# A change to a kernel

A Trainium2 kernel in raw Bass. Each change is traced through the code before it is run; then its result is given, and at the end why.

## The inputs

From the reference program:

~~~python
kernel_name = 'mk_flamingo_gated_d2_seqx_r4_b286a4'
~~~

The reference program's inputs, by name, type and shape:

~~~text
x: float32 [4, 1024, 256]
ctx_1024: float32 [4, 77, 256]
mask_BxS_ff1: float32 [4, 1024]
mask_BxS2_ik0: int32 [4, 77]
g_xattn: float32 [2]
g_ffn: float32 [2]
L0_xattn_Ws: float32 [256, 256]
L0_xattn_W: float32 [256, 256]
L0_xattn_w: float32 [256, 1]
L0_xattn_b: float32 [1, 256]
L0_xattn_Wcw: float32 [1, 256]
L0_xattn_bcw: float32 [1]
L0_xattn_Wcb: float32 [1, 256]
L0_xattn_bcb: float32 [1]
L0_ffn_W: float32 [256, 256]
L0_ffn_b: float32 [256]
L0_ffn_lora_down: float32 [4, 100]
L0_ffn_lora_up: float32 [50, 4]
L0_ffn_down_aux: float32 [100, 256]
L0_ffn_up_aux: float32 [256, 50]
L1_xattn_Wq: float32 [256, 256]
L1_xattn_bq: float32 [256]
L1_xattn_Wk: float32 [256, 256]
L1_xattn_bk: float32 [256]
L1_xattn_Wv: float32 [256, 256]
L1_xattn_bv: float32 [256]
L1_xattn_Wo: float32 [256, 256]
L1_xattn_bo: float32 [256]
L1_ffn_router_w: float32 [16, 256]
L1_ffn_bias: float32 [16]
L1_ffn_gate_w: float32 [16, 256, 256]
L1_ffn_up_w: float32 [16, 256, 256]
L1_ffn_down_w: float32 [16, 256, 256]
L1_ffn_sh_gate_w: float32 [256, 512]
L1_ffn_sh_up_w: float32 [256, 512]
L1_ffn_sh_down_w: float32 [512, 256]
~~~

## The kernel

This version passes the check below. Parts that the changes do not touch are left out, as marked.

~~~python
from contextlib import ExitStack
import numpy as np
import concourse.bass as bass
from concourse import mybir
F32 = mybir.dt.float32
F16 = mybir.dt.float16
I32 = mybir.dt.int32
ALU = mybir.AluOpType
ACT = mybir.ActivationFunctionType
AX = mybir.AxisListType.X
P = 128
D = 256
KC = D // P
B, S, TXT = 4, 1024, 77
TOK = 512
NT = TOK // P
STEPS = B * S // TOK
HALVES = S // TOK
HEADS, DH = 16, 16
HC = P // DH
PAIRS = HC * TXT
PH = PAIRS // 2
PCH = -(-PAIRS // P)
ROWS = [min(P, PAIRS - P * k) for k in range(PCH)]
GRP = -(-TXT // 4)
SL = 4 * GRP
E, NG, EPG, TOPG, TOPK = 16, 4, 4, 2, 4
EX = E + 2
NEG = -1e30
SCALE = 2.5
EPS = 1e-5
HRING = 8
SETS = 2 * GRP
SLOTS = 3 * EX
NORM1, NORM1T, FEAT = 0, 3, 5
PRELUDE = SLOTS - 1 - FEAT
SOFT, FILM, KV, KVN, X1, LN2, LN2T, LIN, LN3, LN3T, QPROJ, PEAK, PEAKT, SCORES, PV, OT, WO, LN4, LN4T, ROUTE = (
    1, 4, 7, 5, 8, 9, 12, 14, 15, 18, 20, 22, 30, (31, 36), (35, 41), 42, 44, 45, 48, 50)
PEAK_SLOTS = [PEAK + u for u in range(NT * KC)]
SCORE_SLOTS = [first + k // 2 for first in SCORES for k in range(PCH)]
BUSY = (LN2T, LN3T, QPROJ, SCORES[0], SCORES[0] + 1, SCORES[0] + 2, SCORES[1], SCORES[1] + 1, OT, LN4T,
        PRELUDE + NORM1T)
TANH_SLOTS = [i for i in range(1, SLOTS - 2) if i not in BUSY]
KV0 = 20
class Step:
    def __init__(self, const, r=None):
        self.const, self.r, self.half = const, r, const % HALVES
    def at(self, per, k):
        return self.const * per + k if self.r is None else self.r * (2 * per) + (self.const * per + k)
    def batch_at(self, per, k):
        return self.batch() * per + k if self.r is None else self.r * per + (self.const // 2 * per + k)
    def batch(self):
        return self.const // 2 if self.r is None else self.r + self.const // 2
    def index(self):
        return self.const if self.r is None else self.r * 2 + self.const
class Chain:
    def __init__(self, eng, sem):
        self.eng, self.sem, self.n, self.per, self.at = eng, sem, 0, None, None
    def begin(self, at):
        self.at, self.n = at, 0
    def end(self):
        assert self.per in (None, self.n)
        self.per = self.n
    def link(self, ins):
        ins.then_inc(self.sem, 1)
        self.n += 1
        self.eng.wait_ge(self.sem, self.at(self.per or 0, self.n))
def build(nc, a, out):
    ctx = ExitStack()
    with ctx:
        ctx.enter_context(nc.allow_non_contiguous_dma(reason="small vectors and matrices, once"))
        def sb(name, shape, dt=F32):
            return ctx.enter_context(nc.sbuf_tensor(name, shape, dt))
        def sem(name):
            return ctx.enter_context(nc.semaphore(name))
        gate_hi, gate_lo, up_hi, up_lo = (sb(n, [P, EX, KC, D], F16) for n in
                                          ("gate_hi", "gate_lo", "up_hi", "up_lo"))
        down_dram = nc.dram_tensor("down_split", [EX, P, 2 * KC * D], F16, kind="Internal").ap()
# ... lines 79 to 96 left out
        gains = sb("gains", [P, 4])
# ... lines 98 to 121 left out
        combine = sb("combine", [P, 2, NT, EX])
        tile3 = sb("tile3", [P, 3, TOK])
        hid_hi, hid_lo = sb("hid_hi", [P, 4, TOK], F16), sb("hid_lo", [P, 4, TOK], F16)
        region = sb("tanh_tiles", [P, HRING * TOK])
        tanh_tiles = region[:, :].rearrange("p (n t) -> p n t", n=HRING)
# ... lines 127 to 135 left out
        lora_dT = work[:, o0 + 100:o0 + 104]
        lora_uT = work[:, o0 + 104:o0 + 154]
        down_aux = work[:, o0 + 154:o0 + 410]
        lora1 = work[:, o0 + 410:o0 + 666]
        lora2 = work[:, o0 + 666:o0 + 922]
# ... lines 141 to 147 left out
        half = PCH * TOK // 2
# ... lines 149 to 153 left out
        rs = work[:, 2048:2048 + 11 * NT * E].rearrange("p (r t e) -> p r t e", r=11, t=NT)
# ... lines 155 to 160 left out
        RING = len(stage)
        down_tmp = [(hid_hi, hid_lo, n) for n in range(4)]
        psF = ctx.enter_context(nc.psum_tensor("psF", [P, 3, 512], F32))
        psG = ctx.enter_context(nc.psum_tensor("psG", [P, 2, 512], F32))
        psU = ctx.enter_context(nc.psum_tensor("psU", [P, 2, 512], F32))
        psY = ctx.enter_context(nc.psum_tensor("psY", [P, 2, D], F32))
        RHO = 2
# ... lines 168 to 177 left out
        setup_pe, setup_dve, setup_act, setup_chain, pool_chain = (
            sem(n) for n in ("setup_pe", "setup_dve", "setup_act", "setup_chain", "pool_chain"))
# ... lines 180 to 182 left out
        feat_ready = sem("feat_ready")
# ... lines 184 to 189 left out
        h_ready = sem("h_ready")
        rho_part = sem("rho_part")
# ... lines 192 to 197 left out
        peakT_ps, peakT_ready = sem("peakT_ps"), sem("peakT_ready")
        sc_ps, p_ready, p_hi_ready, p_lo_ready = (
            sem(n) for n in ("sc_ps", "p_ready", "p_hi_ready", "p_lo_ready"))
        pv_ps, o_ready = sem("pv_ps"), sem("o_ready")
        wo_ps = sem("wo_ps")
        logit_ps, score_ready = sem("logit_ps"), sem("score_ready")
        front_chain = sem("front_chain")
        gu_ps, tanh_done, v_done, g_done, ghi_done, glo_done = (
            sem(n) for n in ("gu_ps", "tanh_done", "v_done", "g_done", "ghi_done", "glo_done"))
        y_ps, y_used = sem("y_ps"), sem("y_used")
        down_loaded = [sem(f"down_loaded{n}") for n in range(3)]
        HID = 2 * EX
        xv = a["x"].rearrange("b (h t p) d -> (b h) p t d", h=HALVES, p=P)
        ov = out.rearrange("b (h t p) d -> (b h) p t d", h=HALVES, p=P)
        def w256(w):
            return w.rearrange("(k p) n -> p k n", p=P)
        def expert(e, what):
            if e < E:
                return w256(a[f"L1_ffn_{what}_w"][e])
            s = e - E
            if what == "down":
                return w256(a["L1_ffn_sh_down_w"][s * D:(s + 1) * D, :])
            return w256(a[f"L1_ffn_sh_{what}_w"][:, s * D:(s + 1) * D])
        staged = [(e, what) for e in range(EX) for what in ("gate", "up", "down")]
        def run(eng, prelude, slot):
            def side_by_side(sc, mi, ex):
                for i in range(SLOTS):
                    slot(i, sc, mi, ex)
                    if prelude and sc and i >= PRELUDE and not (sc.const == STEPS - 1 and sc.r is None):
                        prelude(i - PRELUDE, Step(sc.const + 1, sc.r))
            if prelude:
                for j in range(FEAT + 1):
                    prelude(j, Step(0))
            side_by_side(Step(0), None, None)
            side_by_side(Step(1), Step(0), None)
            side_by_side(Step(2), Step(1), Step(0))
            with eng.Fori(0, STEPS // 2 - 2) as r:
                side_by_side(Step(3, r), Step(2, r), Step(1, r))
                side_by_side(Step(4, r), Step(3, r), Step(2, r))
            side_by_side(Step(STEPS - 1), Step(STEPS - 2), Step(STEPS - 3))
            side_by_side(None, Step(STEPS - 1), Step(STEPS - 2))
            side_by_side(None, None, Step(STEPS - 1))
        def earlier(ex, e):
            if e >= 0:
                return ex, e
            return (Step(ex.const - 1, ex.r), e + EX) if ex.const else None
        def halves_at(ex, i):
            e, k = i // 3, i % 3
            if k == 0:
                return None
            due = earlier(ex, e - 3 + k)
            return (*due, 2 - k) if due else None
        last_halves = [(EX - 2, 1), (EX - 1, 0), (EX - 1, 1)]
        def kv_stage(i, sc, st):
            if st is None:
                return (sc, i - KV0) if sc and sc.const == 0 else (None, 0)
            return (st, i - KV) if st.half == 0 and st.const else (None, 0)
        def kv_parts(n):
            if n < 4:
                c, cut = n // 2, slice(n % 2 * PH, (n % 2 + 1) * PH)
                return K_lo[:, c, cut], K_hi[:, c, cut], kv32[:, n % 2, 0:PH]
            m, rows = n - 4, ROWS[n - 4]
            return (V_lo[0:rows, m], V_hi[0:rows, m, :, 0:P],
                    kv32[0:rows, n % 2, 0:D].rearrange("p (c d) -> p c d", c=KC))
        block = ctx.enter_context(nc.Block())
        @block.sync
        def _(sp):
            def load_x(st):
                if st.const:
                    sp.wait_ge(xn_ready, st.at(3, -2))
                sp.dma_start(xin[:, :, :], xv[st.index()]).then_inc(x_loaded, 16)
            def load_scan(st):
                if st.const:
                    sp.wait_ge(xn_scan, st.at(1, 0))
                sp.dma_start(xscan[:, :, :], xv[st.index()]).then_inc(xscan_loaded, 16)
            load_scan(Step(0))
            sp.dma_start(ctx_rows[0:TXT], a["ctx_1024"].rearrange("b t d -> t b d")).then_inc(text_loaded, 16)
# ... lines 275 to 286 left out
            sp.dma_start(up_rows, a["L0_ffn_up_aux"].rearrange("(c p) u -> p c u", p=P)).then_inc(lora_loaded, 16)
            sp.dma_start(lora_dT[0:100], a["L0_ffn_lora_down"].rearrange("r d -> d r")).then_inc(lora_loaded, 16)
            sp.dma_start(lora_uT[0:4], a["L0_ffn_lora_up"].rearrange("u r -> r u")).then_inc(lora_loaded, 16)
            sp.dma_start(down_aux[0:100], a["L0_ffn_down_aux"]).then_inc(lora_loaded, 16)
            sp.dma_start(rw_rows[0:E], a["L1_ffn_router_w"].rearrange("e (k p) -> e k p", k=KC)).then_inc(lora_loaded, 16)
# ... lines 292 to 312 left out
            def load_down(st, e):
                if e < 3:
                    if st.const:
                        sp.wait_ge(y_ps, st.at(HID, 2 * (e - 3) + 2))
                else:
                    sp.wait_ge(y_ps, st.at(HID, 2 * (e - 3) + 2))
                sp.dma_start(down[:, e % 3].rearrange("p a b c -> p (a b c)"), down_dram[e]).then_inc(down_loaded[e % 3], 16)
# ... lines 320 to 346 left out
        def _(pool):
# ... lines 348 to 376 left out
            pool.memset(peakT[:, :], 0.0).then_inc(consts, 1)
            def slot(i, sc, st, ex):
                if ex and i % 3 > 0:
                    q = 2 * (i // 3) + i % 3 - 1
                    pool.wait_ge(ghi_done, ex.at(HID, q + 1))
                    if q >= 4 or ex.const:
                        pool.wait_ge(y_ps, ex.at(HID, 2 * (q // 2) - 2))
                    pool.tensor_tensor(hid_lo[:, q % 4], tile3[:, q % 3], hid_hi[:, q % 4], ALU.subtract).then_inc(glo_done, 1)
                kst, k0 = kv_stage(i, sc, st)
                if kst and 0 <= k0 < KVN:
                    for n in range(2 * k0, min(2 * (k0 + 1), 9)):
                        pool.wait_ge(kv_hi, kst.batch_at(9, n + 1))
                        lo, hi, src = kv_parts(n)
                        pool.tensor_tensor(lo, src, hi, ALU.subtract).then_inc(kv_lo, 1)
                if st is None:
                    return
                for m in range(2 * PCH):
                    if i == SCORE_SLOTS[m]:
                        k, rows = m % PCH, ROWS[m % PCH]
                        pool.wait_ge(p_hi_ready, st.at(2 * PCH, m + 1))
                        pool.tensor_tensor(p_lo[0:rows, k], p32[0:rows, m % 2], p_hi[0:rows, k], ALU.subtract).then_inc(p_lo_ready, 1)
            run(pool, None, slot)
        @block.tensor
        def _(pe):
            def product(out_, terms):
                for n, (lh, ll, rh, rl) in enumerate(terms):
                    pe.matmul(out_, lh, rh, start=n == 0, stop=False)
                    pe.matmul(out_, lh, rl, start=False, stop=False)
                    last = pe.matmul(out_, ll, rh, start=False, stop=n == len(terms) - 1)
                return last
            def turn(out_, in_, rows=P):
                return pe.transpose(out_, in_, ident[0:rows, 0:rows])
            pe.wait_ge(consts, 1)
            pe.wait_ge(text_loaded, 64)
            for b in range(B):
                for k in range(KC):
                    last = turn(psG[:, k, b * TXT:(b + 1) * TXT], ctx_rows[0:TXT, b, k * P:(k + 1) * P], TXT)
            last.then_inc(setup_pe, 1)
            pe.wait_ge(setup_dve, 1)
            for c in range(KC):
                for k in range(KC):
                    last = pe.matmul(psU[:, c, 0:B * TXT], Ws[:, k, c * P:(c + 1) * P], ctxT[:, k, :],
                                     start=k == 0, stop=k == KC - 1)
            last.then_inc(setup_pe, 1)
            def setup_rest():
                pe.wait_ge(wc_loaded, 80)
                for n in range(2):
                    for k in range(KC):
                        last = pe.matmul(psG[:, n, 0:B * TXT], wc_cols[:, n, k:k + 1].to_broadcast([P, P]), ctxT[:, k, :],
                                         start=k == 0, stop=k == KC - 1)
                last.then_inc(setup_pe, 1)
                pe.wait_ge(lora_loaded, 80)
                for c in range(2):
                    pe.transpose(psY[0:50, 0, c * P:(c + 1) * P], up_rows[:, c, :], ident[:, :])
                for k in range(KC):
                    turn(psY[:, 1, 128 + k * E:128 + (k + 1) * E], rw_rows[0:E, k, :], E)
                pe.matmul(psF[0:4, 2, 0:D], lora_dT[0:100, :], down_aux[0:100, :], start=True, stop=True).then_inc(setup_pe, 1)
                pe.wait_ge(setup_dve, 4)
                pe.matmul(psF[0:50, 2, 0:D], lora_uT[0:4, 0:50], lora1[0:4, :], start=True, stop=True).then_inc(setup_pe, 1)
                pe.wait_ge(setup_dve, 5)
                pe.wait_ge(small_loaded[1], 16)
                wnat = small_stage[1].rearrange("p (o d) -> p o d", o=2)
                for k in range(KC):
                    pe.matmul(psU[:, k, 0:D], lora2[0:50, k * P:(k + 1) * P], up_auxT[0:50, :], start=True, stop=False)
                    for o in range(2):
                        last = pe.matmul(psU[:, k, o * P:(o + 1) * P], wnat[:, o, k * P:(k + 1) * P], ident[:, :],
                                         start=False, stop=o == 1)
                last.then_inc(setup_pe, 1)
            def gate_up(ex, q):
                e, f = q // 2, q % 2
                if q == 0:
                    pe.wait_ge(lo_ready, ex.at(8, 8))
                if ex.const == 0 and f == 0:
                    pe.wait_ge(split_done, 3 * e + 2)
                if q >= 2 or ex.const:
                    pe.wait_ge(g_done, ex.at(HID, q - 1))
                for ps, wh, wl in ((psG, gate_hi, gate_lo), (psU, up_hi, up_lo)):
                    last = product(ps[:, f], [(wh[:, e, k, f * P:(f + 1) * P], wl[:, e, k, f * P:(f + 1) * P],
                                               eT_hi[:, ex.half, k], eT_lo[:, ex.half, k]) for k in range(KC)])
                last.then_inc(gu_ps, 1)
            def down_half(ex, e, hf):
                if hf == 0:
                    pe.wait_ge(glo_done, ex.at(HID, 2 * e + 2))
                    pe.wait_ge(down_loaded[e % 3], ex.at(6 * 16, 16 * (e // 3 + 1)))
                if 2 * e + hf or ex.const:
                    pe.wait_ge(y_used, ex.at(HID, 2 * e + hf))
                for t in (2 * hf, 2 * hf + 1):
                    last = product(psY[:, t % 2], [(hid_hi[:, (2 * e + f) % 4, t * P:(t + 1) * P],
                                                    hid_lo[:, (2 * e + f) % 4, t * P:(t + 1) * P],
                                                    down[:, e % 3, 0, f], down[:, e % 3, 1, f]) for f in range(2)])
                last.then_inc(y_ps, 1)
            def transpose_x(done):
                for c in range(KC):
                    for t in range(NT):
                        last = turn(psF[:, c, t * P:(t + 1) * P], xn[:, t, c * P:(c + 1) * P])
                    last.then_inc(done, 1)
            def rho_set(st, g, c):
                js = range(min(4, TXT - 4 * g))
                pe.wait_ge(h_ready, st.at(2 * TXT, 8 * g + (c + 1) * len(js)))
                for j in js:
                    n = 8 * g + c * len(js) + j
                    last = pe.matmul(psF[32 * j:32 * j + 32, RHO, :], wslide[:, c, 31 - g:63 - g], tanh_tiles[:, n % HRING],
                                     start=g == 0 and c == 0, stop=c == 1 and 4 * (g + 1) + j >= TXT)
                last.then_inc(rho_part, 1)
            def prelude(j, st):
                if j == NORM1T:
                    pe.wait_ge(xn_scan, st.at(1, 1))
                    if st.const == 1:
                        pe.wait_ge(kv_hi, 9)
                    if st.const >= 2:
                        pe.wait_ge(score_ready, st.at(1, -1))
                    transpose_x(xT_scan)
                if j == FEAT:
                    if st.const == 0:
                        pe.wait_ge(setup_dve, 3)
                    pe.wait_ge(lo_scan, st.at(2, 2))
                    for c in range(KC):
                        last = product(psF[:, c], [(W0h[:, k, c * P:(c + 1) * P], W0l[:, k, c * P:(c + 1) * P],
                                                    xT_hi[:, k], xT_lo[:, k]) for k in range(KC)])
                    last.then_inc(feat_ps, 1)
            def scan(i, st):
                for s in range(SETS):
                    if i == TANH_SLOTS[s] + 1:
                        if s == 0:
                            if st.const == 0:
                                pe.wait_ge(consts, 2)
                            else:
                                pe.wait_ge(rhoT_ready, st.at(1, 0))
                        rho_set(st, s // 2, s % 2)
            def slot(i, sc, st, ex):
                if sc and sc.const == 0 and i == 0:
                    setup_rest()
                if ex:
                    k = i % 3
                    due = halves_at(ex, i)
                    if due:
                        down_half(*due)
                    if k < 2:
                        gate_up(ex, 2 * (i // 3) + k)
                if sc:
                    scan(i, sc)
                kst, k0 = kv_stage(i, sc, st)
                if kst and 0 <= k0 < KVN:
                    if k0 == 0:
                        pe.wait_ge(ctx8_ready, kst.batch_at(1, 1))
                        if kst.const:
                            pe.wait_ge(sm_sub, kst.at(1, 1))
                        else:
                            pe.wait_ge(feat_ready, 2)
                    flat_hi = ctx8_hi.rearrange("p k h t -> p k (h t)")
                    flat_lo = ctx8_lo.rearrange("p k h t -> p k (h t)")
# ... lines 528 to 544 left out
                if i == SOFT:
                    pe.wait_ge(rhoT_ready, st.at(1, 1))
                    if st.const < STEPS - 1:
                        pe.wait_ge(feat_ready, st.at(2, 4))
                    else:
                        pe.wait_ge(score_ready, st.at(1, 0))
# ... lines 551 to 594 left out
                for m in range(2 * PCH):
                    if i == SCORE_SLOTS[m]:
# ... lines 597 to 608 left out
                        pe.matmul(dst, head_sel[:, c].rearrange("p h t -> p (h t)")[:, cut], peakT[:, :],
                                  start=False, stop=True).then_inc(sc_ps, 1)
                if i in PV:
                    c = PV.index(i)
# ... lines 613 to 649 left out
        def _(act):
            def high_half(dst, ready, per, n, st, done):
                for c in range(KC):
                    act.wait_ge(ready, st.at(per, 2 * n + c + 1))
                    act.copy(dst[:, c], psF[:, c]).then_inc(done, 1)
            def prelude(j, st):
                if j == NORM1T:
                    high_half(xT_hi, xT_scan, 2, 0, st, hi_scan)
            def scan(i, st):
                for s in range(SETS):
                    if i == TANH_SLOTS[s]:
                        g, c = s // 2, s % 2
                        if s == 0:
                            act.wait_ge(feat_ready, st.at(2, 2))
                            if st.const == 0:
                                act.wait_ge(rows_loaded, 128)
                                act.activation(gains[:, :], gains[:, :], ACT.Tanh).then_inc(setup_act, 1)
                        js = range(min(4, TXT - 4 * g))
                        if s >= 2:
                            act.wait_ge(rho_part, st.at(SETS, s - 1))
                        for j in js:
                            n = 8 * g + c * len(js) + j
                            act.activation(tanh_tiles[:, n % HRING], feat[:, c], ACT.Tanh,
                                           bias=text_now[:, c, 4 * g + j:4 * g + j + 1]).then_inc(h_ready, 1)
            def slot(i, sc, st, ex):
                if sc:
                    scan(i, sc)
                if ex:
                    if i % 3 > 0:
                        q = 2 * (i // 3) + i % 3 - 1
                        act.wait_ge(g_done, ex.at(HID, q + 1))
                        if q >= 4 or ex.const:
                            act.wait_ge(y_ps, ex.at(HID, 2 * (q // 2) - 2))
                        else:
                            act.wait_ge(down_stored[q], 32 * len(range(q, EX, 4)))
                        act.copy(hid_hi[:, q % 4], tile3[:, q % 3]).then_inc(ghi_done, 1)
                    if i % 3 < 2:
                        q = 2 * (i // 3) + i % 3
                        act.wait_ge(gu_ps, ex.at(HID, q + 1))
                        if q >= 3 or ex.const:
                            act.wait_ge(glo_done, ex.at(HID, q - 2))
                        else:
                            act.wait_ge(split_done, len(staged))
                        act.activation(tile3[:, q % 3], psG[:, q % 2], ACT.Tanh, scale=0.5).then_inc(tanh_done, 1)
                if st is None:
                    return
                if i == SOFT + 1:
                    act.wait_ge(sm_sub, st.at(1, 1))
                    act.activation(sm[:, 2], sm[:, 1], ACT.Exp).then_inc(sm_exp, 1)
                if i == FILM:
                    act.wait_ge(film_in, st.at(1, 1))
                    for n in range(2):
                        last = act.activation(film[:, n], film[:, n], ACT.Tanh, bias=bc_row[:, n:n + 1])
                    last.then_inc(film_ready, 1)
                if i == LN2T:
                    high_half(xT_hi, xT_ps, 8, 0, st, hi_ready)
                if i == LN3T:
                    high_half(xT_hi, xT_ps, 8, 1, st, hi_ready)
                if i == QPROJ:
                    for c in range(KC):
                        act.wait_ge(q32_ready, st.at(2, c + 1))
                        act.copy(qT_hi[:, c], xn_t[:, c]).then_inc(q_hi, 1)
                if i == PEAKT:
                    act.wait_ge(peakT_ps, st.at(1, 1))
                    act.mul(peakT[0:32, :], psF[0:32, 0], -1.0).then_inc(peakT_ready, 1)
                for m in range(2 * PCH):
                    if i == SCORE_SLOTS[m]:
                        k, rows = m % PCH, ROWS[m % PCH]
                        act.wait_ge(sc_ps, st.at(2 * PCH, m + 1))
                        if m >= 2:
                            act.wait_ge(p_lo_ready, st.at(2 * PCH, m - 1))
                        act.activation(p32[0:rows, m % 2], psF[0:rows, k % 2], ACT.Exp).then_inc(p_ready, 1)
                if i == OT:
                    high_half(xT_hi, xT_ps, 8, 2, st, hi_ready)
                if i == LN4T:
                    if st.const >= 2:
                        act.wait_ge(gu_ps, st.at(HID, -HID))
                    high_half(eT_hi[:, st.half], xT_ps, 8, 3, st, hi_ready)
                if i == ROUTE:
                    act.wait_ge(logit_ps, st.at(1, 1))
                    act.activation(rs[:, 0], psF[:, 0, 0:NT * E].rearrange("p (t e) -> p t e", t=NT), ACT.Tanh,
                                   scale=0.5).then_inc(score_ready, 1)
            run(act, prelude, slot)
        @block.vector
        def _(dve):
            su = Chain(dve, setup_chain)
            su.begin(lambda per, k: k)
            fr = Chain(dve, front_chain)
            sn = Chain(dve, scan_chain)
            kv = Chain(dve, kv_chain)
            def split(ch, hi, lo, src):
                ch.link(dve.tensor_copy(hi, src))
                return dve.tensor_tensor(lo, src, hi, ALU.subtract)
            su.link(dve.memset(coef_w[:, :, :], 0.0))
            su.link(dve.memset(coef_b[:, :, :], 0.0))
            su.link(dve.memset(text_mask[:, :, :], -3e38))
            def setup_text():
                dve.wait_ge(setup_pe, 1)
                su.link(dve.tensor_copy(ctxT, psG[:, :, 0:B * TXT]))
                split(su, ctxT_hi[:, :, :], ctxT_lo[:, :, :], ctxT).then_inc(setup_dve, 1)
                dve.wait_ge(setup_pe, 2)
                dve.wait_ge(text_loaded, 64)
                for c in range(KC):
                    last = dve.tensor_scalar(text_bias[:, c, :], psU[:, c, 0:B * TXT], bcol[:, c:c + 1], None, ALU.add)
                last.then_inc(setup_dve, 1)
                dve.wait_ge(small_loaded[0], 16)
                split(su, W0h[:, :, :], W0l[:, :, :], small_stage[0].rearrange("p (k d) -> p k d", k=KC)).then_inc(setup_dve, 1)
            def setup_rest():
                def by_slot(dst, src, op):
                    whole = TXT // 4
                    d = dst.rearrange("p (j i) -> p i j", j=4)
                    op(d[:, 0:whole, :], src[:, 0:4 * whole].rearrange("p (i j) -> p i j", j=4))
                    su.link(op(d[:, whole, 0:TXT - 4 * whole], src[:, 4 * whole:TXT]))
                dve.wait_ge(setup_pe, 3)
                dve.wait_ge(wc_loaded, 80)
                for b in range(B):
                    for n, dst in enumerate((coef_w, coef_b)):
                        by_slot(dst[:, b], psG[:, n, b * TXT:(b + 1) * TXT], lambda d, s: dve.tensor_copy(d, s))
                    by_slot(text_mask[:, b], mask_int[:, b],
                            lambda d, s: dve.tensor_scalar(d, s, 1.0, -NEG, ALU.subtract, ALU.mult))
                dve.wait_ge(setup_pe, 4)
                dve.tensor_copy(up_auxT[0:50, :], psY[0:50, 0, :])
                split(su, RWh[:, :, :], RWl[:, :, :], psY[:, 1, 128:128 + KC * E].rearrange("p (k e) -> p k e", k=KC))
                dve.tensor_copy(lora1[0:4, :], psF[0:4, 2, 0:D]).then_inc(setup_dve, 1)
                dve.wait_ge(setup_pe, 5)
                dve.tensor_copy(lora2[0:50, :], psF[0:50, 2, 0:D]).then_inc(setup_dve, 1)
                for n, (hi, lo) in ((2, (Wkh, Wkl)), (3, (Wvh, Wvl)), (4, (Wqh, Wql)), (5, (Woh, Wol))):
                    dve.wait_ge(small_loaded[n], 16)
                    split(su, hi[:, :, :], lo[:, :, :], small_stage[n].rearrange("p (k d) -> p k d", k=KC))
                dve.wait_ge(setup_pe, 6)
                split(su, W1h[:, :, :], W1l[:, :, :], psU[:, :, 0:D]).then_inc(setup_dve, 1)
                dve.wait_ge(setup_act, 1)
                dve.wait_ge(rows_loaded, 128)
                dve.tensor_scalar(b1_row[:, :], b1_row[:, :], gains[:, 2:3], None, ALU.mult)
                dve.tensor_scalar(bo_row[:, :], bo_row[:, :], gains[:, 1:2], None, ALU.mult)
                dve.tensor_scalar(bq[:, :], bq[:, :], float(DH) ** -0.5, None, ALU.mult)
                su.link(dve.memset(combine[:, :, :, E:EX], 0.5))
                su.link(dve.tensor_scalar(combine[:, :, :, E:EX], combine[:, :, :, E:EX], gains[:, 3:4], None, ALU.mult))
                dve.wait_ge(consts, 9)
            def split_expert(n):
                e, what = staged[n]
                dve.wait_ge(stage_loaded[n % RING], 16 * (n // RING + 1))
                if what == "down":
                    if e >= 4:
                        dve.wait_ge(down_stored[e % 4], 32 * (e // 4))
                    hi, lo, src = hid_hi[:, e % 4], hid_lo[:, e % 4], stage[n % RING]
                else:
                    hi, lo = (gate_hi, gate_lo) if what == "gate" else (up_hi, up_lo)
                    hi, lo, src = hi[:, e], lo[:, e], stage[n % RING].rearrange("p (k d) -> p k d", k=KC)
                split(su, hi, lo, src).then_inc(split_done, 1)
# ... lines 800 to 812 left out
            def inverse_root(ch, rstd):
                ch.link(dve.tensor_scalar(rstd.bitcast(I32), veps[:, :].bitcast(I32), -0.5, 1597463007.0,
                                          ALU.mult, ALU.add))
                for _ in range(3):
                    ch.link(dve.tensor_tensor(nwt[:, :], rstd, rstd, ALU.mult))
                    ch.link(dve.scalar_tensor_tensor(out=nwt[:, :], in0=nwt[:, :], scalar=-0.5, in1=veps[:, :],
                                                     op0=ALU.mult, op1=ALU.mult))
                    ch.link(dve.scalar_tensor_tensor(out=rstd, in0=nwt[:, :], scalar=1.5, in1=rstd,
                                                     op0=ALU.add, op1=ALU.mult))
            def normalise(ch, src, norm, done):
                inverse_root(ch, norm[:, 1])
                for t in range(NT):
                    last = dve.tensor_scalar(xn[:, t, :], src[:, t, :], norm[:, 0, t:t + 1], norm[:, 1, t:t + 1],
                                             ALU.subtract, ALU.mult)
                last.then_inc(done, 1)
            def low_half(hi, lo, ready, per, n, st, done):
                for c in range(KC):
                    dve.wait_ge(ready, st.at(per, 2 * n + c + 1))
                    dve.tensor_tensor(lo[:, c], psF[:, c], hi[:, c], ALU.subtract).then_inc(done, 1)
            def compare(v, n, a_, b_):
                mine = v.unsqueeze(3).to_broadcast([P, NT, n, n])
                theirs = v.unsqueeze(2).to_broadcast([P, NT, n, n])
                low = lower[:, 0:n, 0:n].unsqueeze(1).to_broadcast([P, NT, n, n])
                dve.tensor_tensor(a_, theirs, mine, ALU.is_gt)
                fr.link(dve.tensor_tensor(b_, theirs, mine, ALU.is_equal))
                fr.link(dve.tensor_tensor(b_, b_, low, ALU.mult))
            def count(dst, a_, b_):
                fr.link(dve.tensor_tensor(a_, a_, b_, ALU.add))
                fr.link(dve.tensor_reduce(dst, a_, AX, ALU.add))
            def route(part, st):
                score, biased = rs[:, 1], rs[:, 2]
                by = biased.rearrange("p t (g n) -> p t g n", g=NG)
                if part == 0:
                    dve.wait_ge(score_ready, st.at(1, 1))
                    fr.link(dve.tensor_scalar(score, rs[:, 0], 0.5, 0.5, ALU.mult, ALU.add))
                    fr.link(dve.tensor_tensor(biased, score, rbias[:, :].unsqueeze(1).to_broadcast([P, NT, E]), ALU.add))
                    group_part(by)
                if part == 1:
                    compare(rs[:, 6], E, rank_a, rank_b)
                if part == 2:
                    count(rs[:, 7], rank_a, rank_b)
                if part == 3:
                    choose(st, score)
            def group_part(by):
                q4 = [rs[:, 3, :, 4 * n:4 * n + 4] for n in range(4)]
                dve.tensor_tensor(q4[0], by[:, :, :, 0], by[:, :, :, 1], ALU.max)
                dve.tensor_tensor(q4[1], by[:, :, :, 0], by[:, :, :, 1], ALU.min)
                dve.tensor_tensor(q4[2], by[:, :, :, 2], by[:, :, :, 3], ALU.max)
                fr.link(dve.tensor_tensor(q4[3], by[:, :, :, 2], by[:, :, :, 3], ALU.min))
                top, mid, rest_, second = [rs[:, 4, :, 4 * n:4 * n + 4] for n in range(4)]
                dve.tensor_tensor(top, q4[0], q4[2], ALU.max)
                dve.tensor_tensor(mid, q4[0], q4[2], ALU.min)
                fr.link(dve.tensor_tensor(rest_, q4[1], q4[3], ALU.max))
                fr.link(dve.tensor_tensor(second, mid, rest_, ALU.max))
                gscore, grank, chosen, off = [rs[:, 5, :, 4 * n:4 * n + 4] for n in range(4)]
                fr.link(dve.tensor_tensor(gscore, top, second, ALU.add))
                a4, b4 = (work[:, n:n + NT * NG * NG].rearrange("p (t e f) -> p t e f", t=NT, e=NG) for n in (0, 1024))
                compare(gscore, NG, a4, b4)
                count(grank, a4, b4)
                fr.link(dve.tensor_scalar(chosen, grank, float(TOPG), None, ALU.is_lt))
                fr.link(dve.tensor_scalar(off, chosen, 1.0, None, ALU.subtract))
                masked = rs[:, 6].rearrange("p t (g n) -> p t g n", g=NG)
                fr.link(dve.tensor_tensor(masked, by, chosen.unsqueeze(3).to_broadcast([P, NT, NG, EPG]), ALU.mult))
                fr.link(dve.tensor_tensor(masked, masked, off.unsqueeze(3).to_broadcast([P, NT, NG, EPG]), ALU.add))
            def choose(st, score):
                fr.link(dve.tensor_scalar(rs[:, 8], rs[:, 7], float(TOPK), None, ALU.is_lt))
                fr.link(dve.tensor_tensor(rs[:, 9], rs[:, 8], score, ALU.mult))
                total, scale = rs[:, 10, :, 0], rs[:, 10, :, 1]
                fr.link(dve.tensor_reduce(total, rs[:, 9], AX, ALU.add))
                fr.link(dve.tensor_scalar(total, total, 1e-20, None, ALU.add))
                fr.link(dve.reciprocal(scale, total))
                fr.link(dve.tensor_scalar(scale, scale, 0.5 * SCALE, gains[:, 3:4], ALU.mult, ALU.mult))
                fr.link(dve.tensor_tensor(combine[:, st.half, :, 0:E], rs[:, 9],
                                          scale.unsqueeze(2).to_broadcast([P, NT, E]), ALU.mult))
            def add_y(ex, e, hf):
                dve.wait_ge(y_ps, ex.at(HID, 2 * e + hf + 1))
                if e:
                    dve.wait_ge(y_used, ex.at(HID, 2 * (e - 1) + hf + 1))
                for t in (2 * hf, 2 * hf + 1):
                    xt = x[:, ex.half, t]
                    last = dve.scalar_tensor_tensor(out=xt, in0=psY[:, t % 2], scalar=combine[:, ex.half, t, e:e + 1],
                                                    in1=xt, op0=ALU.mult, op1=ALU.add)
                last.then_inc(y_used, 1)
            def prelude(j, st):
                if j == NORM1:
                    sn.begin(st.at)
                    dve.wait_ge(xscan_loaded, st.at(16, 16))
                    moments(sn, xscan, scan_norm[:, st.half])
                if j == NORM1 + 1:
                    normalise(sn, xscan, scan_norm[:, st.half], xn_scan)
                    if st.const == 0:
                        setup_text()
                if j == NORM1T:
                    low_half(xT_hi, xT_lo, hi_scan, 2, 0, st, lo_scan)
                if j == FEAT:
                    if st.const:
                        dve.wait_ge(h_ready, st.at(2 * TXT, 0))
                    dve.wait_ge(feat_ps, st.at(1, 1))
                    dve.tensor_copy(feat[:, :, :], psF[:, 0:KC]).then_inc(feat_ready, 1)
                    dve.tensor_copy(text_now[:, :, :], text_bias[:, :, bass.ds(st.batch() * TXT, TXT)]).then_inc(feat_ready, 1)
                    sn.end()
            def scan(i, st):
                if st.const == 0:
                    if i == 0:
                        setup_rest()
                    for n in range(len(staged) * i // (SLOTS - 3), min(len(staged) * (i + 1) // (SLOTS - 3), len(staged))):
                        split_expert(n)
            def slot(i, sc, st, ex):
                if ex:
# ... lines 922 to 925 left out
                    if k < 2:
                        q = 2 * e + k
                        dve.wait_ge(tanh_done, ex.at(HID, q + 1))
                        dve.scalar_tensor_tensor(out=tile3[:, q % 3], in0=tile3[:, q % 3], scalar=1.0, in1=psG[:, k],
                                                 op0=ALU.add, op1=ALU.mult).then_inc(v_done, 1)
                        dve.wait_ge(v_done, ex.at(HID, q + 1))
                        dve.tensor_tensor(tile3[:, q % 3], tile3[:, q % 3], psU[:, k], ALU.mult).then_inc(g_done, 1)
                if st and i == 0:
                    fr.begin(st.at)
                    dve.wait_ge(rho_part, st.at(SETS, SETS))
                    dve.tensor_copy(rhoT, psF[:, RHO]).then_inc(rhoT_ready, 1)
                if sc:
                    scan(i, sc)
                kst, k0 = kv_stage(i, sc, st)
                if kst and k0 == -2:
                    kv.begin(kst.batch_at)
                    t0 = kst.batch() * TXT
                    for dst, src in ((ctx8_hi, ctxT_hi), (ctx8_lo, ctxT_lo)):
                        for k2 in range(KC):
                            s = src[:, k2, bass.ds(t0, TXT)].unsqueeze(1).to_broadcast([P, HC, TXT])
# ... lines 946 to 1022 left out
                if i == QPROJ:
                    for c in range(KC):
                        dve.wait_ge(q_ps, st.at(2, c + 1))
                        dve.tensor_scalar(xn_t[:, c], psF[:, c], float(DH) ** -0.5, bq[:, c:c + 1], ALU.mult,
                                          ALU.add).then_inc(q32_ready, 1)
                    for c in range(KC):
                        dve.wait_ge(q_hi, st.at(2, c + 1))
# ... lines 1030 to 1058 left out
                        xj = xs[:, 2 * j:2 * j + 2].rearrange("p t d -> p (t d)")
                        last = dve.scalar_tensor_tensor(out=xj, in0=psF[:, j], scalar=gains[:, 1:2], in1=xj,
                                                        op0=ALU.mult, op1=ALU.add)
                    fr.link(last)
                if i == LN4T:
                    low_half(eT_hi[:, st.half], eT_lo[:, st.half], hi_ready, 8, 3, st, lo_ready)
                if ROUTE <= i < SLOTS:
                    route(i - ROUTE, st)
                if i == SLOTS - 1:
                    fr.end()
            run(dve, prelude, slot)
            for e, hf in last_halves:
                add_y(Step(STEPS - 1), e, hf)
INPUTS = ["x", "ctx_1024", "mask_BxS2_ik0", "g_xattn", "g_ffn",
# ... lines 1073 to 1078 left out
def kernel(**inputs):
# ... lines 1080 to 1083 left out
    for name in INPUTS:
        v = np.ascontiguousarray(inputs[name])
        arrays[f"in_{name}"] = v
        args[name] = nc.dram_tensor(f"in_{name}", v.shape, mybir.dt.from_np(v.dtype), kind="ExternalInput").ap()
    out = nc.dram_tensor("out_x", (B, S, D), F32, kind="ExternalOutput").ap()
# ... lines 1089 to 1092 left out
~~~

## The check

Each version is built for the chip and then run in the instruction-level simulator with its race detector on. The run must end, and the outputs must be finite and agree with the reference within bounds. A version can fail by a data race, a semaphore race, a deadlock, NaN or inf, wrong values, a read of memory that it has not written, or a refusal by the build. The simulator fills memory that was never written with NaN and refuses most reads of bytes that still belong to an earlier tile.

## Change 1, to the kernel above

~~~diff
--- before.py
+++ after.py
@@ -32,15 +32,18 @@
 HRING = 8
 SETS = 2 * GRP
 SLOTS = 3 * EX
-NORM1, NORM1T, FEAT = 0, 3, 5
-PRELUDE = SLOTS - 1 - FEAT
 SOFT, FILM, KV, KVN, X1, LN2, LN2T, LIN, LN3, LN3T, QPROJ, PEAK, PEAKT, SCORES, PV, OT, WO, LN4, LN4T, ROUTE = (
     1, 4, 7, 5, 8, 9, 12, 14, 15, 18, 20, 22, 30, (31, 36), (35, 41), 42, 44, 45, 48, 50)
 PEAK_SLOTS = [PEAK + u for u in range(NT * KC)]
 SCORE_SLOTS = [first + k // 2 for first in SCORES for k in range(PCH)]
-BUSY = (LN2T, LN3T, QPROJ, SCORES[0], SCORES[0] + 1, SCORES[0] + 2, SCORES[1], SCORES[1] + 1, OT, LN4T,
-        PRELUDE + NORM1T)
-TANH_SLOTS = [i for i in range(1, SLOTS - 2) if i not in BUSY]
+ROUTE_SLOTS = [ROUTE, ROUTE + 2, ROUTE + 3]
+NORM1, NORM1T, FEAT, COPY = 0, 3, 5, 6
+PRELUDE = [48, 49, 51, 53, 53]
+PRELUDE0 = [42, 43, 45, 47, 53]
+PHASES = [NORM1, NORM1 + 1, NORM1T, FEAT, COPY]
+BUSY = (LN2T, LN3T, QPROJ, SCORES[0], SCORES[0] + 1, SCORES[0] + 2, SCORES[1], SCORES[1] + 1, OT, LN4T, PRELUDE[2])
+BUSY1 = (2, 5, LN2T, PEAK, PEAK + 2, PEAK + 4, PEAK + 6, SCORES[0], SCORES[0] + 1, SCORES[0] + 2, SCORES[1] + 1)
+TANH_SLOTS, TANH_SLOTS1 = ([i for i in range(1, SLOTS - 2) if i not in busy][:SETS] for busy in (BUSY, BUSY1))
 KV0 = 20
 class Step:
     def __init__(self, const, r=None):
@@ -53,6 +56,13 @@
         return self.const // 2 if self.r is None else self.r + self.const // 2
     def index(self):
         return self.const if self.r is None else self.r * 2 + self.const
+def tanh_slots(st):
+    return TANH_SLOTS1 if st.const == 1 and st.r is None else TANH_SLOTS
+def preludes(i, sc):
+    if sc is None or (sc.const == STEPS - 1 and sc.r is None):
+        return []
+    slots = PRELUDE if sc.const or sc.r is not None else PRELUDE0
+    return [(phase, Step(sc.const + 1, sc.r)) for phase, at in zip(PHASES, slots) if at == i]
 class Chain:
     def __init__(self, eng, sem):
         self.eng, self.sem, self.n, self.per, self.at = eng, sem, 0, None, None
@@ -201,7 +211,7 @@
         pv_ps, o_ready = sem("pv_ps"), sem("o_ready")
         wo_ps = sem("wo_ps")
         logit_ps, score_ready = sem("logit_ps"), sem("score_ready")
-        front_chain = sem("front_chain")
+        front_chain, route_chain = sem("front_chain"), sem("route_chain")
         gu_ps, tanh_done, v_done, g_done, ghi_done, glo_done = (
             sem(n) for n in ("gu_ps", "tanh_done", "v_done", "g_done", "ghi_done", "glo_done"))
         y_ps, y_used = sem("y_ps"), sem("y_used")
@@ -223,11 +233,9 @@
             def side_by_side(sc, mi, ex):
                 for i in range(SLOTS):
                     slot(i, sc, mi, ex)
-                    if prelude and sc and i >= PRELUDE and not (sc.const == STEPS - 1 and sc.r is None):
-                        prelude(i - PRELUDE, Step(sc.const + 1, sc.r))
             if prelude:
-                for j in range(FEAT + 1):
-                    prelude(j, Step(0))
+                for phase in PHASES:
+                    prelude(phase, Step(0))
             side_by_side(Step(0), None, None)
             side_by_side(Step(1), Step(0), None)
             side_by_side(Step(2), Step(1), Step(0))
@@ -426,13 +434,14 @@
                                          start=k == 0, stop=k == KC - 1)
                 last.then_inc(setup_pe, 1)
                 pe.wait_ge(lora_loaded, 80)
+                pe.wait_ge(feat_ready, 2)
                 for c in range(2):
                     pe.transpose(psY[0:50, 0, c * P:(c + 1) * P], up_rows[:, c, :], ident[:, :])
                 for k in range(KC):
                     turn(psY[:, 1, 128 + k * E:128 + (k + 1) * E], rw_rows[0:E, k, :], E)
-                pe.matmul(psF[0:4, 2, 0:D], lora_dT[0:100, :], down_aux[0:100, :], start=True, stop=True).then_inc(setup_pe, 1)
+                pe.matmul(psF[0:4, 0, 0:D], lora_dT[0:100, :], down_aux[0:100, :], start=True, stop=True).then_inc(setup_pe, 1)
                 pe.wait_ge(setup_dve, 4)
-                pe.matmul(psF[0:50, 2, 0:D], lora_uT[0:4, 0:50], lora1[0:4, :], start=True, stop=True).then_inc(setup_pe, 1)
+                pe.matmul(psF[0:50, 0, 0:D], lora_uT[0:4, 0:50], lora1[0:4, :], start=True, stop=True).then_inc(setup_pe, 1)
                 pe.wait_ge(setup_dve, 5)
                 pe.wait_ge(small_loaded[1], 16)
                 wnat = small_stage[1].rearrange("p (o d) -> p o d", o=2)
@@ -496,7 +505,7 @@
                     last.then_inc(feat_ps, 1)
             def scan(i, st):
                 for s in range(SETS):
-                    if i == TANH_SLOTS[s] + 1:
+                    if i == tanh_slots(st)[s] + 1:
                         if s == 0:
                             if st.const == 0:
                                 pe.wait_ge(consts, 2)
@@ -504,8 +513,6 @@
                                 pe.wait_ge(rhoT_ready, st.at(1, 0))
                         rho_set(st, s // 2, s % 2)
             def slot(i, sc, st, ex):
-                if sc and sc.const == 0 and i == 0:
-                    setup_rest()
                 if ex:
                     k = i % 3
                     due = halves_at(ex, i)
@@ -515,6 +522,10 @@
                         gate_up(ex, 2 * (i // 3) + k)
                 if sc:
                     scan(i, sc)
+                for phase, nx in preludes(i, sc):
+                    prelude(phase, nx)
+                if sc and sc.const == 0 and i == 3:
+                    setup_rest()
                 kst, k0 = kv_stage(i, sc, st)
                 if kst and 0 <= k0 < KVN:
                     if k0 == 0:
@@ -657,7 +668,7 @@
                     high_half(xT_hi, xT_scan, 2, 0, st, hi_scan)
             def scan(i, st):
                 for s in range(SETS):
-                    if i == TANH_SLOTS[s]:
+                    if i == tanh_slots(st)[s]:
                         g, c = s // 2, s % 2
                         if s == 0:
                             act.wait_ge(feat_ready, st.at(2, 2))
@@ -691,6 +702,8 @@
                         else:
                             act.wait_ge(split_done, len(staged))
                         act.activation(tile3[:, q % 3], psG[:, q % 2], ACT.Tanh, scale=0.5).then_inc(tanh_done, 1)
+                for phase, nx in preludes(i, sc):
+                    prelude(phase, nx)
                 if st is None:
                     return
                 if i == SOFT + 1:
@@ -735,6 +748,7 @@
             su = Chain(dve, setup_chain)
             su.begin(lambda per, k: k)
             fr = Chain(dve, front_chain)
+            rc = Chain(dve, route_chain)
             sn = Chain(dve, scan_chain)
             kv = Chain(dve, kv_chain)
             def split(ch, hi, lo, src):
@@ -770,9 +784,9 @@
                 dve.wait_ge(setup_pe, 4)
                 dve.tensor_copy(up_auxT[0:50, :], psY[0:50, 0, :])
                 split(su, RWh[:, :, :], RWl[:, :, :], psY[:, 1, 128:128 + KC * E].rearrange("p (k e) -> p k e", k=KC))
-                dve.tensor_copy(lora1[0:4, :], psF[0:4, 2, 0:D]).then_inc(setup_dve, 1)
+                dve.tensor_copy(lora1[0:4, :], psF[0:4, 0, 0:D]).then_inc(setup_dve, 1)
                 dve.wait_ge(setup_pe, 5)
-                dve.tensor_copy(lora2[0:50, :], psF[0:50, 2, 0:D]).then_inc(setup_dve, 1)
+                dve.tensor_copy(lora2[0:50, :], psF[0:50, 0, 0:D]).then_inc(setup_dve, 1)
                 for n, (hi, lo) in ((2, (Wkh, Wkl)), (3, (Wvh, Wvl)), (4, (Wqh, Wql)), (5, (Woh, Wol))):
                     dve.wait_ge(small_loaded[n], 16)
                     split(su, hi[:, :, :], lo[:, :, :], small_stage[n].rearrange("p (k d) -> p k d", k=KC))
@@ -851,8 +865,6 @@
                     compare(rs[:, 6], E, rank_a, rank_b)
                 if part == 2:
                     count(rs[:, 7], rank_a, rank_b)
-                if part == 3:
-                    choose(st, score)
             def group_part(by):
                 q4 = [rs[:, 3, :, 4 * n:4 * n + 4] for n in range(4)]
                 dve.tensor_tensor(q4[0], by[:, :, :, 0], by[:, :, :, 1], ALU.max)
@@ -874,16 +886,19 @@
                 masked = rs[:, 6].rearrange("p t (g n) -> p t g n", g=NG)
                 fr.link(dve.tensor_tensor(masked, by, chosen.unsqueeze(3).to_broadcast([P, NT, NG, EPG]), ALU.mult))
                 fr.link(dve.tensor_tensor(masked, masked, off.unsqueeze(3).to_broadcast([P, NT, NG, EPG]), ALU.add))
-            def choose(st, score):
-                fr.link(dve.tensor_scalar(rs[:, 8], rs[:, 7], float(TOPK), None, ALU.is_lt))
-                fr.link(dve.tensor_tensor(rs[:, 9], rs[:, 8], score, ALU.mult))
+            def choose(st):
+                rc.begin(st.at)
+                score = rs[:, 1]
+                rc.link(dve.tensor_scalar(rs[:, 8], rs[:, 7], float(TOPK), None, ALU.is_lt))
+                rc.link(dve.tensor_tensor(rs[:, 9], rs[:, 8], score, ALU.mult))
                 total, scale = rs[:, 10, :, 0], rs[:, 10, :, 1]
-                fr.link(dve.tensor_reduce(total, rs[:, 9], AX, ALU.add))
-                fr.link(dve.tensor_scalar(total, total, 1e-20, None, ALU.add))
-                fr.link(dve.reciprocal(scale, total))
-                fr.link(dve.tensor_scalar(scale, scale, 0.5 * SCALE, gains[:, 3:4], ALU.mult, ALU.mult))
-                fr.link(dve.tensor_tensor(combine[:, st.half, :, 0:E], rs[:, 9],
+                rc.link(dve.tensor_reduce(total, rs[:, 9], AX, ALU.add))
+                rc.link(dve.tensor_scalar(total, total, 1e-20, None, ALU.add))
+                rc.link(dve.reciprocal(scale, total))
+                rc.link(dve.tensor_scalar(scale, scale, 0.5 * SCALE, gains[:, 3:4], ALU.mult, ALU.mult))
+                rc.link(dve.tensor_tensor(combine[:, st.half, :, 0:E], rs[:, 9],
                                           scale.unsqueeze(2).to_broadcast([P, NT, E]), ALU.mult))
+                rc.end()
             def add_y(ex, e, hf):
                 dve.wait_ge(y_ps, ex.at(HID, 2 * e + hf + 1))
                 if e:
@@ -904,7 +919,7 @@
                         setup_text()
                 if j == NORM1T:
                     low_half(xT_hi, xT_lo, hi_scan, 2, 0, st, lo_scan)
-                if j == FEAT:
+                if j == COPY:
                     if st.const:
                         dve.wait_ge(h_ready, st.at(2 * TXT, 0))
                     dve.wait_ge(feat_ps, st.at(1, 1))
@@ -930,12 +945,16 @@
                                                  op0=ALU.add, op1=ALU.mult).then_inc(v_done, 1)
                         dve.wait_ge(v_done, ex.at(HID, q + 1))
                         dve.tensor_tensor(tile3[:, q % 3], tile3[:, q % 3], psU[:, k], ALU.mult).then_inc(g_done, 1)
+                if ex and i == 0:
+                    choose(ex)
                 if st and i == 0:
                     fr.begin(st.at)
                     dve.wait_ge(rho_part, st.at(SETS, SETS))
                     dve.tensor_copy(rhoT, psF[:, RHO]).then_inc(rhoT_ready, 1)
                 if sc:
                     scan(i, sc)
+                for phase, nx in preludes(i, sc):
+                    prelude(phase, nx)
                 kst, k0 = kv_stage(i, sc, st)
                 if kst and k0 == -2:
                     kv.begin(kst.batch_at)
@@ -1062,8 +1081,8 @@
                     fr.link(last)
                 if i == LN4T:
                     low_half(eT_hi[:, st.half], eT_lo[:, st.half], hi_ready, 8, 3, st, lo_ready)
-                if ROUTE <= i < SLOTS:
-                    route(i - ROUTE, st)
+                if i in ROUTE_SLOTS:
+                    route(ROUTE_SLOTS.index(i), st)
                 if i == SLOTS - 1:
                     fr.end()
             run(dve, prelude, slot)
~~~

### Trace

1. The diff, in order.
 - Constants: `PRELUDE` becomes `[48,49,51,53,53]`. `PRELUDE0=[42,43,45,47,53]` serves step 0, `PHASES=[0,1,3,5,6]` names the phases, and `TANH_SLOTS1` serves step 1. `ROUTE_SLOTS=[50,52,53]`.
 - `tanh_slots` and `preludes` are new functions.
 - Semaphore `route_chain` is new.
 - `run` no longer issues preludes after a slot. It issues only Step(0)'s five phases first.
 - PE: `setup_rest` moves from slot 0 to slot 3, after `scan`. It gains `wait_ge(feat_ready, 2)`, and two products move from psF bank 2 to bank 0. Preludes now run inside the slot.
 - ACT: the tanh slots follow the step, and preludes precede the `st is None` return.
 - DVE: the lora copies read bank 0, and `choose` moves to the next pass's slot 0 on chain `rc`. The feature copy becomes phase COPY.

2. Do the slot lists have 40 entries? EX=18, SLOTS=54, GRP=20, SETS=40. `range(1,52)` has 51 numbers. BUSY is 12,18,20,31,32,33,36,37,42,48,51, eleven distinct, which leaves 40 ending at 50. BUSY1 is 2,5,12,22,24,26,28,31,32,33,37, also eleven, which leaves 40 ending at 51. Rho sets follow one slot later, at 51 and 52 at the latest. Both fit inside 54.

3. Can step 1's new list make a cycle? ACT's set s waits `rho_part` for set s-2, issued by PE at `slots[s-2]+1`, which is below `slots[s]`. PE waits `h_ready` of the slot before. Set 39 is tanh at 51 and rho at 52. COPY for step 2 at 53 waits `h_ready` 308, which is met. DVE's next slot 0 waits `rho_part` 80, also met. Both engines select by `st.const == 1 and st.r is None`, so the looped steps (const 3 and 4) take the ordinary list. Each wait points to an earlier slot.

4. Does Step(0)'s prelude still run whole? DVE handles phases 0, 1, 3 and 6; PE handles 3 and 5; ACT handles 3. PE's FEAT waits `setup_dve` 3, given by `setup_text` in DVE phase 1, then `lo_scan` 2. COPY waits `feat_ps` 1 and raises `feat_ready` to 2. `sn.end()` sits in COPY, so the chain closes once per step.

5. Does moving `setup_rest` on PE deadlock slot 0? DVE stops in its own `setup_rest` at `setup_pe` 3. PE runs rho sets at slots 2 and 3 first. These need `consts` 2 and ACT's tanh; ACT needs `feat_ready` 2, which DVE gave before stopping, and `rows_loaded`. The tanh tiles had no wait on PE's setup before either, since sets 0 and 1 fill all eight ring tiles with no `rho_part` wait. PE then reaches setup at slot 3 and DVE moves on.

6. Is bank 0 free for the lora products? FEAT wrote psF banks 0 and 1, and DVE's copy reads them. The text copy giving the second `feat_ready` follows on the same DVE queue, and each copy carries its own increment, so value 2 needs both. ACT's reads came before `hi_scan`, which DVE's `lo_scan` follows and FEAT waited for. The first product is read by lora1's copy (`setup_dve` 4), which PE waits for before the second. The lora2 copy gives 5, and PE waits for it before continuing. Rho now accumulates in bank 2 from slot 2, which setup no longer touches. The Trainium skill's PSUM page says a first matmul clears written bits over the whole bank in its quadrants, so bank 2 would have lost quadrant 0's and 1's sums; bank 0 holds no open group.

7. PRELUDE0. Slot 42 computes moments and slot 43 writes xn. PE's transposes at 45 wait `xn_scan` 2 and `kv_hi` 9. Step 0's KV runs from slot 20 for five slots, so `kv_hi` arrives earlier. FEAT at 47 writes banks 0 and 1 and COPY reads them at 53; between them only rho (bank 2) uses psF, because `mi` is None. COPY waits `h_ready` 154, whose last tanh is at 50. xT is next needed in step 1.

8. Does the earlier slot 42 hang on `xscan_loaded` 32? SP's place for `load_scan(Step(1))` is left out, as is the `stage` list whose length is RING. DVE has made 54*43//51 = 45 splits after slot 42, against 51 after slot 48 before. If SP put that load behind all stage loads, fewer than nine stage buffers would lock. Nothing printed shows this, and any alias of stage buffers with xn or xT is also unseen. This stays as an open risk.

9. Do later passes suffer from preludes running inside the slot? At 48 the moments now precede `low_half` of LN4T. That half uses psF and eT, not veps. At 49, xn is overwritten after LN4T's low half, whose `hi_ready` wait implies the transposes are done. At 51 PE waits `score_ready` const-1, raised by ACT at 50. At 53 FEAT waits `lo_scan` from 51, and COPY precedes `route` part 2, which touches other bytes. The exact PE slot of the logits is left out; ACT and DVE both consume them at 50.

10. `choose` at the next slot 0. It reads `rs[:,7]` and `rs[:,1]`, finished by `fr.link` at slots 53 and 50. Could another engine overwrite work columns 2048 to 2751 first? ACT's middle-stage writes wait on `sm_sub`, `film_in` and later DVE products, all issued after `choose`. Pool follows those too. ACT's scan and expert writes go to other tensors. ACT writes `rs[:,0]` again only at the next ROUTE.

11. Is combine ready? Current expert 0's down half starts at slot 7, where e-3+k=0. Late add_y calls belong to the previous step, the other half of combine. The final pass has `ex` Step(7), so `choose` runs for all eight steps.

12. Chain counts: `rc` has seven links. Step(0) waits 1..7, Step(1) waits 8..14, and Step(1,r) uses 14r+7+n; the passes are uniform. `fr` loses seven links in every step, so its assertion holds. Chained DVE reads after writes keep semaphore waits, one of the cures that the Trainium skill's VectorE page names for a same-engine read-after-write.

13. Weighing: no printed line gives a fault. The riskiest new access is psF bank 0 in PE's setup, closed by `pe.wait_ge(feat_ready, 2)` and the `setup_dve` 4 and 5 waits. The remaining doubt is SP's load order and aliases against slot 42; a failure there would be a hang or a race. The forecast is a pass.

Verdict before the run: it passes the check (chance of passing: 80 in 100).

### Result

The version failed with a data race.

~~~text
RaceCondition: Single-core race (core 0)
WRITE(tanh_tiles) without proper synchronization with prior op READ(tanh_tiles) which is PE instruction #275, but this WRITE is only synchronized with PE instructions through #274.
Prior Instruction I-2004 :  PE Matmult wait:S[h_ready]>=153 out=[dt.float32@psF_set+1024:[[1536, 32], [1, 512]]] in=[dt.float32@tanh_tiles_set:[[4096, 128], [1, 512]], dt.float32@wslide_set+12:[[126, 128], [1, 32]]] start_tensor_calc=False stop_tensor_calc=False tile_size=(128, 32) tile_position=(0, 0)  update:S[rho_part]++1
Current Instruction I-11717 : ACT Activation wait:S[feat_ready]>=4 out=[dt.float32@tanh_tiles_set:[[4096, 128], [1, 512]]] in=[dt.float32@feat_set:[[1024, 128], [1, 512]], dt.float32@text_now_set:[[154, 128], [1, 1]], 1, 0] func=ActivationFunctionType.Tanh  update:S[h_ready]++1
~~~

## Trying a fix

The current instruction, ACT's write waiting `feat_ready` >= 4, is Step(1)'s set 0: `st.at(2, 2)` is 4. The prior PE read waits `h_ready` >= 153: Step(0), set 38, tile n = 152, ring entry 0. ACT's set 39 waited only for `rho_part` 38, so sets 38 and 39 stay uncovered. Before, FEAT followed every rho set on PE, so `feat_ps`, through DVE's copy and `feat_ready`, also covered those reads. `PRELUDE0` puts FEAT at 47, while sets 38 and 39 run on PE at 50 and 51. COPY at 53 waits for tanh writes and `feat_ps`, not for these reads. The entry 47 set it off. A repair needs PE completion of all 40 sets before ring reuse; a direct ACT wait supplies it and keeps the early FEAT. It also covers entry 1 (n = 153) and set 1's entries.

~~~diff
--- before.py
+++ after.py
@@ -673,4 +673,6 @@
                         if s == 0:
                             act.wait_ge(feat_ready, st.at(2, 2))
+                            if st.const:
+                                act.wait_ge(rho_part, st.at(SETS, 0))
                             if st.const == 0:
                                 act.wait_ge(rows_loaded, 128)
~~~

For Step(1) the new wait is `rho_part` 40, reached after PE's set 39, so every earlier ring read precedes the write. Looped steps count 80r plus 40 times const, the sum PE has reached. The last increment belongs to the previous pass and needs no later tanh, so no cycle arises. Later increments on PE follow the counted ones. A hidden race over left-out aliases or the moved `choose` is the remaining risk; a pass is likelier. Chance of passing: 85 in 100.

The patched version passed the check.

The run confirms that `rho_part` 40 before Step(1)'s first tanh closes the report and that nothing else fails the check; the patched version was not run on a chip. The patch cures the fault and keeps the early FEAT and both slot lists. It gives up Step(1)'s refill of entries 0 and 1 ahead of their last readers, which was never legal. In later steps, FEAT at slot 53 already supplies that order.

## Why change 1 failed

The rule is that another engine's overwrite of a reused tile must be ordered after its last reader, by a wait on that reader or by a chain of waits that implies it is done. It comes from the race report and from the Trainium skill's overview, by which engines run independently and meet only through semaphores.

The lines of ACT's `scan` had no ring wait of their own at a step's start, since `if s >= 2` exempts the first two sets. The in-order `PE` queue protected them: `feat_ps` came behind the last rho read. A chip has the same unordered overwrite; whether its timing would lose is not run.

The trace in hindsight. Step 7 went wrong. It noted FEAT at 47 and "COPY waits `h_ready` 154, whose last tanh is at 50", then checked only psF and xT. It never asked what else `feat_ready` had been ordering. Step 3 looked at the ring's waits for a cycle only, not for an overwrite. Step 5 even stated that sets 0 and 1 fill all eight ring tiles "with no `rho_part` wait", and did not carry this to Step(1), where those tiles hold earlier data.

The printed code was enough to see it: the exemption of two sets, the reach of the last ring wait, and FEAT's new slot beside the last rho slots. So step 13's "no printed line gives a fault" is false. It named psF bank 0 as the riskiest new access; the report is on `tanh_tiles`.

Step 11 also has a wrong slot, without effect on the result: `halves_at` gives expert 0's first down half at slot 5 (e=1, k=2), and slot 7 is its second; both come after `choose` at slot 0. Step 8's doubt about a hang was not what failed; the patched version passes with the slot lists unchanged, so it is not met there.

To carry over. When a producer is moved earlier on its queue, list every buffer whose reuse relied on that producer's semaphore implying that earlier-issued reads on the same engine were done. Check the first refill of a ring in the next step against the last reads of the previous one, for each special slot list.
